# A change to a kernel

A Trainium2 kernel in raw Bass. Each change is traced through the code before it is run; then its result is given, and at the end why.

## The inputs

The reference program's inputs, by name, type and shape:

~~~text
x: float32 [16, 256, 256]
ctx_1024: float32 [16, 256, 256]
L0_xattn_gamma_media: float32 [256]
L0_xattn_beta_media: float32 [256]
L0_xattn_gamma_lat: float32 [256]
L0_xattn_beta_lat: float32 [256]
L0_xattn_Wq: float32 [256, 1024]
L0_xattn_bq: float32 [1024]
L0_xattn_Wkv: float32 [256, 2048]
L0_xattn_bkv: float32 [2048]
L0_xattn_Wo: float32 [1024, 256]
L0_xattn_bo: float32 [256]
L0_ffn_W1: float32 [1024, 256]
L0_ffn_b1: float32 [1024]
L0_ffn_W2: float32 [256, 1024]
L0_ffn_b2: float32 [256]
L0_ffn_scale: float32 []
L1_xattn_Wq_w: float32 [256, 256]
L1_xattn_Wq_b: float32 [256]
L1_xattn_Wk_w: float32 [256, 256]
L1_xattn_Wk_b: float32 [256]
L1_xattn_Wv_w: float32 [256, 256]
L1_xattn_Wv_b: float32 [256]
L1_ffn_Wg: float32 [8, 256, 256]
L1_ffn_Wu: float32 [8, 256, 256]
L1_ffn_Wd: float32 [8, 256, 256]
L1_ffn_Wr: float32 [256, 8]
L1_ffn_temperature: float32 [1]
~~~

## The kernel

This version passes the check below. Parts that the changes do not touch are left out, as marked.

~~~python
import concourse.bass as bass
from concourse import mybir
from contextlib import ExitStack
from dataclasses import dataclass
from typing import Any, Callable
F32 = mybir.dt.float32
F32R = mybir.dt.float32r
ACT = mybir.ActivationFunctionType
ALU = mybir.AluOpType
AX = mybir.AxisListType
P = 128
B = 16
S = 256
D = 256
# ... lines 15 to 17 left out
def f32(ap):
    return ap.bitcast(F32)
class Region:
    def __init__(self, nc, start, size):
        self.nc, self.start, self.top, self.end = nc, start, start, start + size
    def over(self):
        return Region(self.nc, self.start, self.end - self.start)
    def put(self, name, shape, dt=F32, raw=False, odd=None):
        size = 4
        for n in shape[1:]:
            size *= n
        if odd is not None:
            self.top = (self.top - 64 * odd + 127) // 128 * 128 + 64 * odd
        assert self.top + size <= self.end, (name, self.top + size - self.end)
        t = self.nc.alloc_sbuf_tensor_at(name, shape, dt, offset=self.top)
        r = self.nc.alloc_sbuf_tensor_at(name + "_raw", shape, F32, offset=self.top) if raw else None
        self.top += (size + 31) // 32 * 32
# ... lines 35 to 44 stand in the diff
            start += size
@dataclass
class Beside:
    early: Callable
# ... lines 49 to 63 left out
class Order:
    def __init__(self, names, first, before=None, step=0, turn=None):
        self.names, self.first, self.before = names, first, before
        self.step, self.turn = step, turn
# ... lines 68 to 71 left out
    def done(self, name, i):
        if name in self.names[:i]:
            return self.at(len(self.names[:i]) - 1 - self.names[:i][::-1].index(name)) + 1
        back = self.before.index_from_end(name)
        return self.at(-back) + 1
    def index_from_end(self, name):
        return self.names[::-1].index(name) + 1
def latent_attention(nc, ctx, mem, x, ctx_in, x1, g_media, b_media, g_lat, b_lat, Wq, bq, Wkv, bkv, Wo, bo):
    H = 8
    DH = Wq.shape[1] // H
    INNER = H * DH
    KT = 2 * ST
    SK = KT * P
    QSCALE = float(DH) ** -0.5
    RING = 4
    HALF = INNER // 2
    def slot(h, prev, nxt):
# ... lines 89 to 99 left out
        return out + [("T", h, 0), ("T", h, 1)]
    def last_slot(h):
# ... lines 102 to 110 left out
        return out + [("T", h, 0), ("T", h, 1)]
# ... lines 112 to 123 left out
    last = Order(turn_fills(True, False) + [("O", H - 1)], tail_first, Order(loop_names, 0))
    def sem(name):
        return ctx.enter_context(nc.semaphore("a_" + name))
    of = mem.of
    low = of["small"]
# ... lines 129 to 163 left out
    PARTS = ("V0", "K0", "Q0", "V1", "K1", "Q1", "O0", "O1")
    w_in = {part: sem(f"w_in_{part}") for part in PARTS}
    affine_in, c_small, bo_in = sem("affine_in"), sem("c_small"), sem("bo_in")
    consts = sem("consts")
    w_hi, w_lo, bq_ready = sem("w_hi"), sem("w_lo"), sem("bq_ready")
    ring_full, ring_hi, ring_lo = sem("ring_full"), sem("ring_hi"), sem("ring_lo")
    in_x, in_c, in_res = sem("in_x"), sem("in_c"), sem("in_res")
    dve_step, pool_step, took = sem("dve_step"), sem("pool_step"), sem("took")
    var_ready, rstd_ready = sem("var_ready"), sem("rstd_ready")
    ln_ready, lnT_ready, aff_ready, kv_ready = sem("ln_ready"), sem("lnT_ready"), sem("aff_ready"), sem("kv_ready")
    kv_hi = sem("kv_hi")
    sim_full, max_ready, exp_done, inv_ready, prob_ready = (
        sem(n) for n in ("sim_full", "max_ready", "exp_done", "inv_ready", "prob_ready"))
    wo_full, res_ready, x1_ready, x1_out = sem("wo_full"), sem("res_ready"), sem("x1_ready"), sem("x1_out")
# ... lines 178 to 197 left out
    def sync(sp, other):
        def load(part):
# ... lines 200 to 205 left out
            sp.dma_start(weight_part(part)[0], w).then_inc(w_in[part], 16)
# ... lines 207 to 240 left out
    def gpsimd(pool, other):
        def take(s, value):
            pool.wait_ge(s, value)
            pool.sem_inc(took, 1)
# ... lines 245 to 247 left out
        nc.gpsimd.affine_select(out=ident[:], in_=ident[:], compare_op=ALU.not_equal, fill=1.0, base=0,
                                pattern=[[-1, P]], channel_multiplier=1).then_inc(consts, 1)
# ... lines 250 to 260 left out
        def bias_residual(b, prev):
# ... lines 262 to 264 left out
            nc.gpsimd.tensor_tensor(x_res[:], x_res[:], bo_b[:].unsqueeze(1).to_broadcast([P, ST, D]),
                                    ALU.add).then_inc(res_ready, 1)
# ... lines 267 to 289 left out
    def scalar(act, other):
# ... lines 291 to 297 left out
        def weights_high(part):
            act.wait_ge(w_in[part], 16)
            raw, high, _ = weight_part(part)
            nc.scalar.activation(high, raw, ACT.Copy, scale=QSCALE if part[0] == "Q" else 1.0).then_inc(w_hi, 1)
# ... lines 302 to 308 left out
        nc.scalar.activation(bq_s[:], bq_raw[:], ACT.Copy, scale=QSCALE).then_inc(bq_ready, 1)
        act.wait_ge(bq_ready, 1)
        def high_half(order, i):
# ... lines 312 to 323 left out
            elif name[0] == "V":
                nc.scalar.activation(vh[h // KT][:, h % KT, :], bank[:], ACT.Copy).then_inc(ring_hi, 1)
            elif name[0] == "T":
                nc.scalar.activation(pth[:, :, name[2] * P:(name[2] + 1) * P],
                                     bank[:].rearrange("p (k q) -> p k q", k=KT), ACT.Copy).then_inc(ring_hi, 1)
# ... lines 329 to 372 left out
    def vector(dve, other):
        def take(s, value):
            dve.wait_ge(s, value)
            dve.sem_inc(took, 1)
        def norm_stats(b, k):
            src = (c_in, x_in, x_ln)[k]
# ... lines 379 to 389 left out
        def norm_apply(b, k):
            src, dst = ((c_in, c_ln), (x_in, x_ln), (x_ln, x_ln2))[k]
# ... lines 392 to 421 left out
        def low_half(order, i):
# ... lines 423 to 426 left out
            if name[0] == "K":
                nc.vector.scalar_tensor_tensor(ktl[:, h % 2], bank[:], bkv_s[:, 0, h:h + 1], f32(kth[:, h % 2]),
                                               ALU.add, ALU.subtract).then_inc(ring_lo, 1)
# ... lines 430 to 438 left out
            elif name[0] == "T":
                cols = slice(name[2] * P, (name[2] + 1) * P)
                nc.vector.tensor_tensor(ptl[:, :, cols], bank[:].rearrange("p (k q) -> p k q", k=KT),
                                        f32(pth[:, :, cols]), ALU.subtract).then_inc(ring_lo, 1)
            else:
                nc.vector.scalar_tensor_tensor(otl[:, h], bank[:, 0:S], bkv_s[:, 1, h:h + 1], f32(oth[:, h]),
                                               ALU.add, ALU.subtract).then_inc(ring_lo, 1)
# ... lines 446 to 457 left out
        def residual(b):
# ... lines 459 to 461 left out
            nc.vector.tensor_tensor(x_out[:].rearrange("p t d -> p (t d)"), ps_x[:],
                                    x_res[:].rearrange("p t d -> p (t d)"), ALU.add).then_inc(x1_ready, 1)
# ... lines 464 to 517 left out
    def tensor(pe, other):
# ... lines 519 to 542 left out
        def fill(order, i, b):
# ... lines 544 to 548 left out
            if name[0] == "K":
                cols = slice(h * DH, (h + 1) * DH)
                last = product(bank[:], range(DC), lambda c: wkh[:, c, cols], lambda c: wkl[:, c, cols],
                               lambda c: kvh[:, c, :], lambda c: kvl[:, c, :])
            elif name[0] == "Q":
                for j in range(2):
                    cols = slice((2 * h + j) * DH, (2 * h + j + 1) * DH)
                    last = product(bank[:, j * S:(j + 1) * S], range(DC), lambda c: wqh[:, c, cols],
                                   lambda c: wql[:, c, cols], lambda c: kvh[:, c, S:], lambda c: kvl[:, c, S:])
            elif name[0] == "V":
                rows = slice(h % KT * P, (h % KT + 1) * P)
                cols = slice(h // KT * HALF, (h // KT + 1) * HALF)
                last = product(bank[:], range(DC), lambda c: kvh[:, c, rows], lambda c: kvl[:, c, rows],
                               lambda c: wvh[:, c, cols], lambda c: wvl[:, c, cols])
            elif name[0] == "T":
# ... lines 564 to 568 left out
            else:
                pe.wait_ge(ring_lo, order.done(("T", h, ST - 1), i))
                cols = slice(h % KT * DH, (h % KT + 1) * DH)
                last = product(bank[:, 0:S], range(KT), lambda k: vh[h // KT][:, k, cols],
                               lambda k: vl[h // KT][:, k, cols], lambda k: pth[:, k, :], lambda k: ptl[:, k, :])
            last.then_inc(ring_full, 1)
        def project_out(b, order, i, t):
            if t == 0:
                pe.wait_ge(ring_lo, order.done(("O", H - 1), i))
            q = slice(t * P, (t + 1) * P)
# ... lines 579 to 582 left out
        pe.wait_ge(consts, 1)
# ... lines 584 to 625 left out
    def fill_count(h, name):
        at = sum(len(last_slot(k)) for k in range(h))
        return last.at(at + last.names[at:].index(name)) + 1
    names = ("consts", "kv_ready", "x1_ready", "x1_out", "ring_full", "ring_lo", "sim_full", "exp_done", "wo_full", "took")
    sems = dict(zip(names, (consts, kv_ready, x1_ready, x1_out, ring_full, ring_lo, sim_full, exp_done, wo_full, took)))
    return FirstHalf(sync, gpsimd, scalar, vector, tensor, ident, mhalf, (ring, sim, ps_c, ps_x), sems, fill_count)
# ... lines 632 to 638 stand in the diff
    A4 = D // NL
    GOLDEN_CENTER = 1.0 / 2.718281828459045
    GOLDEN_LOWER = 0.5 - 0.2876820724517809
    GOLDEN_UPPER = 0.5
    QSCALE = float(D) ** -0.5
    BANK = {("H", 0): 0, ("H", 1): 1, ("H", 2): 2, ("H", 3): 3, "Y0": 0, "Y1": 1, "V": 2, "B": 0,
            "Q": 1, "S": 3, "T": 0, "A": 2, "O": 1, "C": 3, "R": 0}
    def sem(name):
        return ctx.enter_context(nc.semaphore("b_" + name))
    of = {name: region if name == "low" else region.over() for name, region in mem.of.items()}
    def put(region, name, shape, dt=F32, raw=False, odd=None):
        return of[region].put("b_" + name, shape, dt, raw, odd)
    w1h, (w1_raw, w1l) = put("low", "w1h", [P, DC, HID], F32R, odd=1), put(
        "low", "w1l", [P, DC, HID], F32R, raw=True, odd=1)
# ... lines 653 to 659 stand in the diff
    row_eps, row_rstd = put("low", "row_eps", [ROWS, 1]), put("low", "row_rstd", [ROWS, 1])
    b2_b, bv_b = put("low", "b2_b", [P, D]), put("low", "bv_b", [P, D])
    b1_s = put("low", "b1_s", [P, HC])
    bqk_raw, bqk = put("low", "bqk_raw", [P, 2, DC]), put("low", "bqk", [P, 2, DC, 2], F32R)
    sums, shift = put("low", "sums", [P, 3]), put("low", "shift", [P, 1])
# ... lines 665 to 667 left out
    index = put("low", "index", [P, E])
    stats, mv = put("low", "stats", [P, ST, 6]), put("low", "mv", [P, ST, 2])
    rows = put("low", "rows", [P, 11, ST])
    veps, rstd, nmax, rsum, rinv, wsum, fsum, none_in, some_in, row_shift, peak = (rows[:, n, :] for n in range(11))
    ident, mhalf = first.ident, first.mhalf
    x1_s, ln = put("inputs", "x1_s", [P, ST, D]), put("inputs", "ln", [P, ST, D])
    xth, xtl = (put("inputs", n, [P, DC, S], F32R, odd=0) for n in ("xth", "xtl"))
    gel = [put("inputs", "gel", [P, ST * S])[:]]
    pr = put("inputs", "pr", [P, ST, S])
    gel.append(pr[:].rearrange("p t s -> p (t s)"))
    x2_s = put("inputs", "x2_s", [P, ST, D])
    HROW = S + 16
    hh, hl = (put("w_values", n, [P, HC, HROW], F32R, odd=0) for n in ("hh", "hl"))
    Q, V, PT = (slice(n, n + 3, 2) for n in (1, 4, 5))
    mh, (wk_raw, ml) = put("w_queries", "mh", [P, DC, D], F32R, odd=1), put("w_queries", "ml", [P, DC, D], F32R, raw=True,
                                                                        odd=1)
    wvh, (wv_raw, wvl) = put("w_queries", "wvh", [P, DC, D], F32R, odd=1), put(
        "w_queries", "wvl", [P, DC, D], F32R, raw=True, odd=1)
    cth, (wq_raw, ctl) = put("w_queries", "cth", [P, DC, S], F32R, odd=0), put(
        "w_queries", "ctl", [P, DC, S], F32R, raw=True, odd=0)
    once = {"K": (wk_raw, mh, ml), "Q": (wq_raw, cth, ctl), "V": (wv_raw, wvh, wvl)}
    v_b, rt = put("w_queries", "v_b", [P, D]), put("w_queries", "rt", [P, S])
    wr = put("w_queries", "wr", [P, DC, P], F32R)
# ... lines 691 to 704 left out
        raw, low = put(HOME[e], f"wel{e}", [P, 3, DC, D], F32R, raw=True, odd=1)
# ... lines 706 to 711 left out
    OWN = {("H", 0): ps_c, ("H", 1): ps_x, ("H", 2): ps_c, ("H", 3): ps_x, "Y0": ps_c, "Y1": ps_x, "A": ps_c,
           "M": ps_c, "UV": ps_x, "B": ps_x, "V": ps_c, "Q": ps_x, "S": ps_c, "T": ps_x, "O": ps_x}
    def bank(n, name):
        return OWN[name] if isinstance(n, int) and n == 0 and name in OWN else ring[BANK[name]]
    small_in = sem("small_in")
    w1_in, w2_in, wqkv_in = sem("w1_in"), sem("w2_in"), sem("wqkv_in")
    expert_in = [sem(f"expert_in{e}") for e in range(E)]
    warm_hi, warm_lo = sem("warm_hi"), sem("warm_lo")
# ... lines 720 to 727 stand in the diff
    consts = sem("consts")
    def of_each(what, names):
        return {n: sem(f"{what}_{n if isinstance(n, str) else n[0] + str(n[1])}") for n in names}
    full = of_each("full", [n for n in BANK if n not in ("Y0", "Y1")])
    hi = of_each("hi", [n for n in BANK if n not in ("Y0", "Y1", "O")])
    lo = of_each("lo", [n for n in BANK if n not in ("Y0", "Y1")])
    x1_in, x1_biased, x2_ready, x2_biased = (sem(n) for n in ("x1_in", "x1_biased", "x2_ready", "x2_biased"))
    y_full = sem("y_full")
    ct_in, ct_hi, ct_lo = sem("ct_in"), sem("ct_hi"), sem("ct_lo")
    stats_ready, var_ready, rstd_ready, ln_ready, veps_ready = (
        {w: sem(f"{n}_{w}") for w in "ABC"}
        for n in ("stats_ready", "var_ready", "rstd_ready", "ln_ready", "veps_ready"))
    gel_ready, max_ready = sem("gel_ready"), sem("max_ready")
    gate_full, up_full, silu_done, he_ready, he_hi, he_lo, down_full, acc_ready = (
        sem(n) for n in ("gate_full", "up_full", "silu_done", "he_ready", "he_hi", "he_lo", "down_full", "acc_ready"))
    sig_ready, dist_ready, exps_ready, wts_ready = (
        sem(n) for n in ("sig_ready", "dist_ready", "exps_ready", "wts_ready"))
    route_step = sem("route_step")
    took = first.sems["took"]
    out_done = sem("out_done")
# ... lines 748 to 756 left out
    def w2_rows(tile):
        return tile[:, 0:W2ROW * HC].rearrange("p (c z) -> p c z", z=W2ROW)[:, :, 0:D]
    def w_piece(w, q, tile):
# ... lines 760 to 762 left out
        return w2_rows(tile).rearrange("p (m two) d -> p two m d", two=2)[:, a, :, b * 2 * A4:(b + 1) * 2 * A4]
    W = {"1": (w1_raw, w1h, w1l), "2": (w2_raw, w2h, w2l)}
    def rank_one(w, q, k):
        a, b = divmod(q, 2)
# ... lines 767 to 773 stand in the diff
    WARM_AT = {2: 0, 3: 1, 4: 2, 5: 2, 6: 3, 7: 4}
    def warm_in(slot):
        return [e for e, s in WARM_AT.items() if s == slot]
    x1_t = x1.rearrange("b (t p) d -> b p t d", p=P)
    out_t = out.rearrange("b (t p) d -> b p t d", p=P)
    x1_r = x1.rearrange("b (g r) d -> b g r d", r=ROWS)[:, 0]
    z_t, z_two = z, z.rearrange("b (r two) d -> b two r d", two=2)
    ct_t = ctxT.rearrange("b (c p) s -> b p c s", p=P)
    def sync(sp):
        def take(s, value):
            sp.wait_ge(s, value)
            sp.sem_inc(took, 1)
        def rows_load(n):
# ... lines 787 to 794 stand in the diff
            for c in range(DC):
                sp.dma_start(odd_raw[:, c, :], z_two[n, 1][:, c * P:(c + 1) * P].rearrange("r p -> p r"),
                             allow_slow_non_contiguous=True).then_inc(spread_in, 16)
        def experts_in(e):
            for j, w in enumerate((Wg[e], Wu[e], Wd[e])):
                sp.dma_start(we_raw[e][:, j], w.rearrange("(c p) d -> p c d", p=P)).then_inc(expert_in[e], 16)
        def early(h):
            for dst, src in ((b1_s[:], b1), (bqk_raw[:, 0, :], bq), (bqk_raw[:, 1, :], bk)):
                sp.dma_start(dst, src).then_inc(small_in, 16)
            for dst, src in ((b2_b, b2), (bv_b, bv)):
                sp.dma_start(dst[:], src.to_broadcast([P, D])).then_inc(small_in, 16)
            sp.dma_start(lscale[:], scale.to_broadcast([P, 1])).then_inc(small_in, 16)
# ... lines 807 to 813 left out
        def beside(h, done):
# ... lines 815 to 819 left out
            if done == "input":
                take(lo["H", 2], 1)
# ... lines 822 to 825 left out
                take(x2_ready, 1)
# ... lines 827 to 832 left out
                sp.wait_ge(first.sems["ring_full"], first.fill_count(7, ("T", 7, 1)))
# ... lines 834 to 841 left out
        def rest():
            sp.sem_inc(out_done, 16)
            def turn(t, chain, more, more2, warm):
                if more2:
                    rows_load(t + 2)
                if more:
                    take(ct_lo, t + 1)
                    sp.dma_start(ct_raw[:], ct_t[t + 1]).then_inc(ct_in, 16)
                    take(x2_ready, t + 1)
                    sp.dma_start(x1_s[:], x1_t[t + 1]).then_inc(x1_in, 16)
                if more2:
                    rows_spread(t + 2)
                take(acc_ready, t * E + 2)
# ... lines 855 to 858 left out
    def gpsimd(pool):
        def take(s, value):
            pool.wait_ge(s, value)
            pool.sem_inc(took, 1)
        def rstd_of(n, w):
            take(var_ready[w], n + 1)
            nc.gpsimd.tensor_scalar(veps[:], mv[:, :, 1], EPS, 1.0, ALU.add, ALU.mult).then_inc(veps_ready[w], 1)
            pool.wait_ge(veps_ready[w], n + 1)
            nc.gpsimd.tensor_tensor(rstd[:], veps[:], mhalf[:], ALU.pow).then_inc(rstd_ready[w], 1)
        def bias_x1(n):
            pool.wait_ge(ln_ready["A"], n + 1)
            nc.gpsimd.tensor_tensor(x1_s[:], x1_s[:], b2_b[:].unsqueeze(1).to_broadcast([P, ST, D]), ALU.add)\
                .then_inc(x1_biased, 1)
        def bias_x2(n):
            pool.wait_ge(ln_ready["B"], n + 1)
            nc.gpsimd.tensor_tensor(x2_s[:], x2_s[:], bv_b[:].unsqueeze(1).to_broadcast([P, ST, D]),
                                    ALU.add).then_inc(x2_biased, 1)
# ... lines 876 to 879 left out
        def rows_rstd(n):
            take(row_step, n * 2 + 2)
            nc.gpsimd.tensor_scalar(row_eps[:], row_mv[:, 1:2], EPS, 1.0, ALU.add, ALU.mult).then_inc(row_rstd_step, 1)
            pool.wait_ge(row_rstd_step, n * 2 + 1)
            nc.gpsimd.tensor_tensor(row_rstd[:], row_eps[:], mhalf[0:ROWS, 0:1], ALU.pow).then_inc(row_rstd_step, 1)
        def odd_scaled(n):
            take(spread_in, n * 48 + 48)
            nc.gpsimd.tensor_scalar(odd[:], odd_raw[:], lscale, 1.0, ALU.mult, ALU.mult).then_inc(odd_ready, 1)
            take(odd_ready, n + 1)
        def update(n, w, q):
            if n > 0:
                take(full["H", 3] if w == "1" else y_full, n if w == "1" else n * ST)
            for k in range(2):
                part, row, by = rank_one(w, q, k)
                last = nc.gpsimd.tensor_scalar(part, row, by, 1.0, ALU.mult, ALU.mult)
            last.then_inc(w_made[w], 1)
# ... lines 896 to 907 stand in the diff
            nc.gpsimd.tensor_tensor(low, raw, f32(high), ALU.subtract).then_inc(w_lo[w], 1)
        def expert_low(e):
            for j in range(3):
                pool.wait_ge(warm_hi, 3 * e + 3)
                pool.wait_ge(warm_lo, 3 * e + j)
                raw, dh, dl = expert_piece(e, j)
                nc.gpsimd.tensor_tensor(dl, raw, f32(dh), ALU.subtract).then_inc(warm_lo, 1)
        def early(h):
            if h == 4:
# ... lines 917 to 923 stand in the diff
                rows_rstd(0)
            if h == 3:
                odd_scaled(0)
                update(0, "1", 0)
                update(0, "1", 1)
            if h == 4:
                update(0, "1", 2)
                update(0, "1", 3)
                weights_added(0, "1")
            if h == 5:
                rows_rstd(1)
                update(0, "2", 0)
                update(0, "2", 1)
            if h == 6:
                update(0, "2", 2)
                update(0, "2", 3)
                weights_added(0, "2")
            if h == 7:
                weight_low(0, "1", 0)
                weight_low(0, "1", 1)
        def beside(h, done):
            if (h, done) == (0, "begin"):
                rstd_of(0, "A")
            if (h, done) == (0, "probs"):
                weight_low(0, "1", 2)
                weight_low(0, "1", 3)
                bias_x1(0)
            if (h, done) == (1, "probs"):
                for q in range(4):
                    weight_low(0, "2", q)
            if (h, done) == (2, "probs"):
                odd_scaled(1)
            if (h, done) == (3, "probs"):
# ... lines 957 to 963 stand in the diff
                nc.gpsimd.tensor_copy(bk_wide, f32(bqk[:, 1]).unsqueeze(3).to_broadcast([P, DC, 2, P]))\
                    .then_inc(consts, 1)
                update(1, "1", 0)
                update(1, "1", 1)
            if (h, done) == (4, "begin"):
                rstd_of(0, "B")
            if (h, done) == (4, "probs"):
# ... lines 971 to 974 left out
                update(1, "1", 2)
                update(1, "1", 3)
                weights_added(1, "1")
                update(1, "2", 0)
            if (h, done) == (5, "probs"):
                bias_x1(1)
                for q in range(1, 4):
                    update(1, "2", q)
                weights_added(1, "2")
            if (h, done) == (6, "probs"):
                rows_rstd(2)
            if (h, done) == (7, "probs"):
                rstd_of(0, "C")
                for q in range(4):
                    weight_low(1, "1", q)
        def rest():
            def turn(t, chain, more, more2, warm):
                if more:
                    odd_scaled(t + 1)
# ... lines 994 to 1015 stand in the diff
        def update(n, w, q):
            act.wait_ge(odd_ready, n + 1)
            if w == "1":
                act.wait_ge(full["H", 3], n)
            else:
                act.wait_ge(y_full, n * ST)
            for k in range(2):
                part, row, by = rank_one(w, q, k)
# ... lines 1024 to 1032 stand in the diff
            nc.scalar.activation(high[:], raw[:], ACT.Copy).then_inc(wqkv_hi, 1)
        def folded_high():
            act.wait_ge(m_full, 2)
            nc.scalar.activation(mh[:], halves(OWN["M"]), ACT.Copy, scale=QSCALE).then_inc(wqkv_hi, 1)
# ... lines 1037 to 1042 left out
        def expert_high(e, j):
            act.wait_ge(expert_in[e], 3 * 16)
            raw, high, _ = expert_piece(e, j)
            nc.scalar.activation(high, raw, ACT.Copy).then_inc(warm_hi, 1)
        def context_high(t):
            act.wait_ge(ct_in, t * 16 + 16)
            raw = gel[0].rearrange("p (c s) -> p c s", c=DC) if isinstance(t, int) and t == 0 else ct_raw[:]
            nc.scalar.activation(cth[:], raw, ACT.Copy).then_inc(ct_hi, 1)
# ... lines 1051 to 1053 left out
        def hidden_high(i, e):
            act.wait_ge(he_ready, i * E + e + 1)
            nc.scalar.activation(heh[:, e % 2].rearrange("p c s -> p (c s)"), act_e[:, e % 2, :], ACT.Copy)\
                .then_inc(he_hi, 1)
        def gelu_high(t, n):
# ... lines 1059 to 1066 left out
            act.wait_ge(gel_ready, t * (HC // 2) + n + 1)
            nc.scalar.activation(hh[:, 2 * n:2 * n + 2, 0:S], gel[n % 2].rearrange("p (c s) -> p c s", c=2),
                                 ACT.Copy).then_inc(hi["H", n], 1)
        def copy_high(n, name, dst):
            act.wait_ge(full[name], n + 1)
            nc.scalar.activation(dst, halves(bank(n, name)), ACT.Copy).then_inc(hi[name], 1)
# ... lines 1073 to 1089 left out
        def r_copy(t):
            act.wait_ge(full["R"], 2 * t + 1)
            nc.scalar.activation(rt[:], ring[BANK["R"]][:, 0:S], ACT.Copy).then_inc(hi["R"], 1)
        def tanh_high(t):
            act.wait_ge(lo["R"], t + 1)
            nc.scalar.activation(sig[:], dist[:], ACT.Tanh, scale=thalf[:, 0:1]).then_inc(hi["R"], 1)
        def routing_exps(t):
            act.wait_ge(dist_ready, t + 1)
            nc.scalar.activation(wz[:], dist[:], ACT.Exp, scale=-1.0 / 0.1).then_inc(exps_ready, 1)
            nc.scalar.activation(fb[:], dist[:], ACT.Exp, scale=-1.0 / 0.3).then_inc(exps_ready, 1)
        def early(h):
            if h == 7:
                act.wait_ge(small_in, 16 * 8)
# ... lines 1103 to 1108 stand in the diff
        def beside(h, done):
            if (h, done) == (0, ("V", 5)):
                act.wait_ge(w_ready, 4)
                copy_high(0, "A", xth[:])
                for q in range(4):
                    weight_high(0, "2", q)
# ... lines 1115 to 1118 left out
            if (h, done) == (1, ("T", 1, 1)):
# ... lines 1120 to 1124 left out
            if (h, done) == (3, ("T", 3, 1)):
# ... lines 1126 to 1132 left out
            if (h, done) == (4, ("T", 4, 1)):
# ... lines 1134 to 1138 left out
            if (h, done) == (5, ("T", 5, 1)):
                softmax_exps(0)
            if (h, done) == (6, ("O", 5)):
                copy_high(0, "T", hh[:, PT, 0:S])
# ... lines 1143 to 1148 stand in the diff
                for j in range(3):
                    expert_high(0, j)
            if (h, done) == (8, ("O", 7)):
                for q in range(4):
                    weight_high(1, "2", q)
# ... lines 1154 to 1160 left out
        def rest():
            def turn(t, chain, more, more2, warm):
                i = t - 1
                def experts(slot):
                    for e in warm_in(slot) if warm else ():
# ... lines 1166 to 1177 left out
                experts(1)
                silu(i, 2)
                if chain:
                    context_high(t)
# ... lines 1182 to 1200 stand in the diff
                    row_shift_sums(t)
# ... lines 1202 to 1236 stand in the diff
                    weight_high(t + 1, "2", 2)
                    weight_high(t + 1, "2", 3)
                if chain:
                    tanh_high(t)
            sections_of(act, turn)
        return Beside(early, ahead, beside, rest)
    def vector(dve):
        def take(s, value):
            dve.wait_ge(s, value)
            dve.sem_inc(took, 1)
        def norm_stats(n, w, src):
            for k in range(ST):
                last = nc.vector.bn_stats(stats[:, k, :], src[:, k, :])
            last.then_inc(stats_ready[w], 1)
            take(stats_ready[w], n + 1)
# ... lines 1252 to 1254 left out
        def norm_apply(n, w, src):
            dve.wait_ge(rstd_ready[w], n + 1)
            for k in range(ST):
                last = nc.vector.tensor_scalar(ln[:, k, :], src[:, k, :], mv[:, k, 0:1], rstd[:, k:k + 1],
                                               ALU.subtract, ALU.mult)
            last.then_inc(ln_ready[w], 1)
        def rows_stats(n):
            dve.wait_ge(rows_in, n * 16 + 16)
            nc.vector.bn_stats(row_stats[:], first_rows[:]).then_inc(row_step, 1)
            take(row_step, n * 2 + 1)
            nc.vector.bn_aggr(row_mv[:], row_stats[:]).then_inc(row_step, 1)
        def rows_apply(n):
            dve.wait_ge(row_rstd_step, n * 2 + 2)
            nc.vector.tensor_scalar(first_rows[:], first_rows[:], row_mv[:, 0:1], row_rstd[:], ALU.subtract, ALU.mult)\
                .then_inc(rows_ready, 1)
        def weight_low(n, w, q):
            dve.wait_ge(w_hi[w], n * 4 + q + 1)
            raw, high, low = (w_piece(w, q, tile) for tile in W[w])
            nc.vector.tensor_tensor(low, raw, f32(high), ALU.subtract).then_inc(w_lo[w], 1)
# ... lines 1274 to 1277 left out
        def folded_biases():
            dve.wait_ge(m_full, 1)
            nc.vector.tensor_scalar(v_b[:], OWN["UV"][:, 0:D], QSCALE, None, ALU.mult)
            nc.vector.tensor_reduce(sums[:], OWN["UV"][:, D:D + 6].rearrange("p (n z) -> p n z", z=2), AX.X, ALU.add)\
# ... lines 1282 to 1289 left out
        def expert_low(e, j):
            dve.wait_ge(warm_hi, 3 * e + j + 1)
            if e > 1:
                dve.wait_ge(warm_lo, 3 * e + j)
            raw, dh, dl = expert_piece(e, j)
            nc.vector.tensor_tensor(dl, raw, f32(dh), ALU.subtract).then_inc(warm_lo, 1)
# ... lines 1296 to 1308 left out
        def weigh(i, e):
# ... lines 1310 to 1315 left out
            for k in range(ST):
                last = nc.vector.scalar_tensor_tensor(acc[:, k, :], ps_d[e % 2][:, k * D:(k + 1) * D],
                                                      wts[:, k, e:e + 1], (x2_s if e == 0 else acc)[:, k, :],
                                                      ALU.mult, ALU.add)
# ... lines 1320 to 1372 left out
        def distances(t):
            dve.wait_ge(hi["R"], 2 * t + 2)
            nc.vector.tensor_scalar(sig[:], sig[:], 0.5, 0.5, ALU.mult, ALU.add).then_inc(sig_ready, 1)
# ... lines 1376 to 1442 left out
        def beside(h, done):
# ... lines 1444 to 1455 left out
            if (h, done) == (1, ("T", 1, 1)):
# ... lines 1457 to 1461 left out
            if (h, done) == (3, ("T", 3, 1)):
# ... lines 1463 to 1476 left out
            if (h, done) == (4, ("T", 4, 1)):
# ... lines 1478 to 1482 left out
            if (h, done) == (5, ("T", 5, 1)):
# ... lines 1484 to 1487 left out
            if (h, done) == (6, ("O", 5)):
                copy_low(0, "T", hl[:, PT, 0:S], hh[:, PT, 0:S])
            if (h, done) == (6, ("T", 6, 1)):
                copy_low(1, "A", xtl[:], xth[:])
                rows_apply(2)
            if (h, done) == (7, ("T", 7, 1)):
                third_residual(0)
                norm_stats(0, "C", x2_s)
                for j in range(2):
                    expert_low(0, j)
            if (h, done) == (8, ("O", 7)):
                norm_apply(0, "C", x2_s)
                expert_low(0, 2)
            if (h, done) == (8, "residual"):
                copy_low(0, "C", xcl[:], xch[:])
                for j in range(3):
                    expert_low(1, j)
# ... lines 1505 to 1508 left out
                for q in range(4):
                    weight_low(1, "2", q)
        def rest():
            def turn(t, chain, more, more2, warm):
# ... lines 1513 to 1521 stand in the diff
                        gelu_low(t, n)
                    if n + 1 < 4:
                        routing(i, n + 1)
# ... lines 1525 to 1527 left out
                    context_low(t)
                hidden_low(i, 2)
                if chain:
# ... lines 1531 to 1539 stand in the diff
                hidden_low(i, 3)
                if chain:
                    copy_low(t, "V", hl[:, V, 0:S], hh[:, V, 0:S])
# ... lines 1543 to 1551 stand in the diff
                hidden(i, 4)
                hidden_low(i, 4)
                if chain:
                    queries_low(t)
                weigh(i, 3)
                if more2:
                    rows_stats(t + 2)
                if more:
# ... lines 1560 to 1563 left out
                if warm:
                    for j in range(3):
                        expert_low(6, j)
# ... lines 1567 to 1571 left out
                if chain:
                    copy_low(t, "T", hl[:, PT, 0:S], hh[:, PT, 0:S])
                if warm:
                    for j in range(3):
                        expert_low(7, j)
                hidden(i, 6)
# ... lines 1578 to 1583 stand in the diff
                weigh(i, 5)
# ... lines 1585 to 1604 stand in the diff
    def tensor(pe):
        def product(out, parts, left_h, left_l, right_h, right_l):
            for n, part in enumerate(parts):
                lh, ll, rh, rl = left_h(part), left_l(part), right_h(part), right_l(part)
# ... lines 1609 to 1619 left out
        def h_fill(t, n):
            cd = halves(bank(t, ("H", n)))
            for k in range(2):
                cols = slice((2 * n + k) * P, (2 * n + k + 1) * P)
                last = product(cd[:, k, :], range(DC), lambda c: w1h[:, c, cols], lambda c: w1l[:, c, cols],
                               lambda c: xth[:, c, :], lambda c: xtl[:, c, :])
            last.then_inc(full["H", n], 1)
        def y_fill(t, k):
            q = slice(k * P, (k + 1) * P)
            product(bank(t, f"Y{k}")[:, 0:D], range(HC), lambda c: hh[:, c, q], lambda c: hl[:, c, q],
                    lambda c: w2_rows(w2h)[:, c, :], lambda c: w2_rows(w2l)[:, c, :]).then_inc(y_full, 1)
        def fold():
# ... lines 1632 to 1642 left out
            for k in range(DC):
                cols = slice(k * P, (k + 1) * P)
                last = product(cd[:, k, :], range(DC), lambda c: cth[:, c, cols], lambda c: ctl[:, c, cols],
                               lambda c: mh[:, c, :], lambda c: ml[:, c, :])
            last.then_inc(m_full, 1)
        def q_fill(t):
            cd = halves(bank(t, "Q"))
            for k in range(DC):
                cols = slice(k * P, (k + 1) * P)
                last = product(cd[:, k, :], range(DC), lambda c: mh[:, c, cols], lambda c: ml[:, c, cols],
                               lambda c: xth[:, c, :], lambda c: xtl[:, c, :])
            last.then_inc(full["Q"], 1)
        def v_fill(t):
            cd = halves(bank(t, "V"))
            for k in range(ST):
                q = slice(k * P, (k + 1) * P)
# ... lines 1659 to 1661 left out
        def s_fill(t):
            cd = halves(bank(t, "S"))
            for k in range(ST):
                q = slice(k * P, (k + 1) * P)
# ... lines 1666 to 1668 left out
        def t_fill(t):
            pe.wait_ge(hi["S"], t + 1)
            cd = halves(bank(t, "T"))
# ... lines 1672 to 1674 left out
            last.then_inc(full["T"], 1)
        def o_fill(t):
            pe.wait_ge(lo["T"], t + 1)
            cd = halves(bank(t, "O"))
            for k in range(ST):
                q = slice(k * P, (k + 1) * P)
# ... lines 1681 to 1695 left out
        def into(ps, w, e):
            for k in range(2):
                cols = slice(k * P, (k + 1) * P)
# ... lines 1699 to 1722 left out
        def beside(h, done):
# ... lines 1724 to 1745 left out
            if (h, done) == (4, ("K", 6)):
                pe.wait_ge(x2_ready, 1)
                pe.wait_ge(wqkv_lo, 3)
                pe.wait_ge(consts, 4)
# ... lines 1750 to 1783 left out
        def rest():
            pe.wait_ge(first.sems["x1_ready"], B)
            def turn(t, chain, more, more2, warm):
# ... lines 1787 to 1843 left out
                if more:
# ... lines 1845 to 1893 left out
def kernel(x, ctx_1024, L0_xattn_gamma_media, L0_xattn_beta_media, L0_xattn_gamma_lat, L0_xattn_beta_lat, L0_xattn_Wq,
           L0_xattn_bq, L0_xattn_Wkv, L0_xattn_bkv, L0_xattn_Wo, L0_xattn_bo, L0_ffn_W1, L0_ffn_b1, L0_ffn_W2,
           L0_ffn_b2, L0_ffn_scale, L1_xattn_Wq_w, L1_xattn_Wq_b, L1_xattn_Wk_w, L1_xattn_Wk_b, L1_xattn_Wv_w,
           L1_xattn_Wv_b, L1_ffn_Wg, L1_ffn_Wu, L1_ffn_Wd, L1_ffn_Wr, L1_ffn_temperature):
    import numpy as np
    import concourse.bacc as bacc
    from concourse.bass_utils import run_bass_kernel_spmd
    def arr(a):
        return np.asarray(a)
    def cols(a):
# ... lines 1904 to 1920 stand in the diff
        arrays["in_" + name] = a
        aps[name] = nc.dram_tensor("in_" + name, a.shape, mybir.dt.from_np(a.dtype), kind="ExternalInput").ap()
    out = nc.dram_tensor("out_x", (B, S, D), F32, kind="ExternalOutput").ap()
# ... lines 1924 to 1928 left out
~~~

## The check

Each version is built for the chip and then run in the instruction-level simulator with its race detector on. The run must end, and the outputs must be finite and agree with the reference within bounds. A version can fail by a data race, a semaphore race, a deadlock, NaN or inf, wrong values, a read of memory that it has not written, or a refusal by the build. The simulator fills memory that was never written with NaN and refuses most reads of bytes that still belong to an earlier tile. The race detector takes semaphore waits and drains, with what follows from them, as order. Queue order serves between TensorE's matmuls and transposes, except in the row-tile case below; on another engine it does not order a compute instruction's write after an earlier compute instruction's read, whatever the distance. It also counts as data races, when nothing orders them, two engines on one PSUM bank and 32-partition quadrant, reads included; two matmuls from different row tiles of one tiling mode into one bank and quadrant; and two Pool instructions in which different Q7 cores both read or both write the same 16 partitions, the cores being counted from each operand's start partition. A wait on an engine's compute instruction covers its earlier compute instructions. Most reads of SBUF or PSUM bytes last written under another tensor's name are refused, padding included.

## Change 1, to the kernel above

~~~diff
--- before.py
+++ after.py
@@ -35,10 +35,10 @@
         return (r, t) if raw else t
 KB = 1024
 class Memory:
-    SIZES = (("low", 50688 - 1024), ("small", 1664), ("inputs", 14 * KB), ("w_values", 17 * KB), ("w_queries", 16 * KB + 128),
+    SIZES = (("low", 50688), ("small", 1664), ("inputs", 14 * KB), ("w_values", 17 * KB), ("w_queries", 16 * KB + 128),
              ("values0", 16 * KB + 128), ("w_keys", 24 * KB + 128), ("scores", 24 * KB + 128),
              ("values1", 48 * KB + 128), ("probs", 8 * KB), ("rows", 4 * KB))
-    def __init__(self, nc, start=2176):
+    def __init__(self, nc, start=1152):
         self.of = {}
         for name, size in self.SIZES:
             self.of[name] = Region(nc, start, size)
@@ -632,7 +632,7 @@
 W2ROW = D + 16
 def ffn_attention_experts(nc, ctx, mem, first, x1, z, ctxT, out, W1T, b1, W2T, b2, scale, Wq, bq, Wk, bk, WvT, bv, Wg, Wu,
                           Wd, Wr, temp):
-    HID = W1T.shape[1]
+    HID = W1T.shape[2]
     HC = HID // P
     E = Wg.shape[0]
     NL = 4
@@ -653,7 +653,7 @@
     w2h, (w2_raw, w2l) = put("low", "w2h", [P, W2ROW * HC], F32R, odd=1), put(
         "low", "w2l", [P, W2ROW * HC], F32R, raw=True, odd=1)
     ROWS = 32
-    first_rows = put("low", "first_rows", [ROWS, D])
+    first_rows, turned_rows = put("low", "first_rows", [ROWS, D]), put("low", "turned_rows", [ROWS, D])
     even_b, odd_raw, odd = put("low", "even_b", [P, 2 * NL, D]), put("low", "odd_raw", [P, DC, 2 * NL]), put(
         "low", "odd", [P, DC, 2 * NL])
     row_stats, row_mv = put("low", "row_stats", [ROWS, 6]), put("low", "row_mv", [ROWS, 2])
@@ -720,8 +720,8 @@
     w_misc, w_ready = sem("w_misc"), sem("w_ready")
     w_in = {"1": w1_in, "2": w2_in}
     w_made, w_hi, w_lo = ({w: sem(f"{n}_{w}") for w in "12"} for n in ("w_made", "w_hi", "w_lo"))
-    rows_in, row_step, row_rstd_step, rows_ready, rows_out, spread_in, odd_ready = (sem(n) for n in (
-        "rows_in", "row_step", "row_rstd_step", "rows_ready", "rows_out", "spread_in", "odd_ready"))
+    rows_in, row_step, row_rstd_step, rows_ready, rows_turned, rows_out, spread_in, odd_ready = (sem(n) for n in (
+        "rows_in", "row_step", "row_rstd_step", "rows_ready", "rows_turned", "rows_out", "spread_in", "odd_ready"))
     wqkv_hi, wqkv_lo = sem("wqkv_hi"), sem("wqkv_lo")
     m_full, uv_step = sem("m_full"), sem("uv_step")
     shift_in, shift_ready = sem("shift_in"), sem("shift_ready")
@@ -767,7 +767,7 @@
         i, piece = 2 * b + k, w_piece(w, q, W[w][0])
         if w == "1":
             return piece[:, k * D:(k + 1) * D], even_b[:, i, :], odd[:, a, i:i + 1]
-        return (piece[:, :, k * A4:(k + 1) * A4], even_b[:, NL + i, :].rearrange("p (a m) -> p m a", m=NL),
+        return (piece[:, :, k * A4:(k + 1) * A4], even_b[:, NL + i, :].rearrange("p (m a) -> p m a", m=NL),
                 odd[:, a, NL + i:NL + i + 1])
     def expert_piece(e, j):
         return [w[e][:, j].rearrange("p c d -> p (c d)") for w in (we_raw, weh, wel)]
@@ -787,8 +787,11 @@
             sp.dma_start(first_rows[:], x1_r[n]).then_inc(rows_in, 16)
         def rows_spread(n):
             take(rows_ready, n + 1)
-            sp.dma_start(z_t[n], first_rows[1:1 + 4 * NL, :]).then_inc(rows_out, 16)
-            take(rows_out, n * 16 + 16)
+            sp.dma_start(z_t[n, 0:2 * NL], first_rows[1:1 + 2 * NL, :]).then_inc(rows_out, 16)
+            sp.dma_start(z_two[n, 1, NL:2 * NL], first_rows[2 + 2 * NL:2 + 4 * NL:2, :]).then_inc(rows_out, 16)
+            take(rows_turned, n + 1)
+            sp.dma_start(z_two[n, 0, NL:2 * NL], turned_rows[1 + 2 * NL:1 + 4 * NL:2, :]).then_inc(rows_out, 16)
+            take(rows_out, n * 48 + 48)
             if not (isinstance(n, int) and n == 0):
                 take(w_made["2"], n * 4)
             sp.dma_start(even_b[:], z_two[n, 0].unsqueeze(0).to_broadcast([P, 2 * NL, D])).then_inc(spread_in, 16)
@@ -896,12 +899,10 @@
         def weights_added(n, w):
             take(w_made[w], n * 4 + 4)
             if w == "1":
-                dst, src = w1_raw[:], W1T.rearrange("(c p) n -> p c n", p=P)
+                dst, src = w1_raw[:].rearrange("p c n -> p (c n)"), W1T.rearrange("p c n -> p (c n)")
             else:
-                dst, src = w2_rows(w2_raw), W2T.rearrange("(c p) d -> p c d", p=P)
-            half = dst.shape[1] // 2
-            for c in (slice(0, half), slice(half, 2 * half)):
-                pool.dma_start(dst[:, c], src[:, c], accum_op=ALU.add).then_inc(w_in[w], 16)
+                dst, src = w2_raw[:], W2T.rearrange("p c d -> p (c d)")
+            pool.dma_start(dst, src, accum_op=ALU.add).then_inc(w_in[w], 16)
         def weight_low(n, w, q):
             take(w_hi[w], n * 4 + q + 1)
             raw, high, low = (w_piece(w, q, tile) for tile in W[w])
@@ -917,7 +918,10 @@
                 for e in range(E):
                     last = nc.gpsimd.memset(index[:, e:e + 1], float(e))
                 last.then_inc(consts, 1)
-                pool.wait_ge(consts, 1)
+                for c in range(HC):
+                    last = nc.gpsimd.memset(f32(w2_raw[:, c * W2ROW + D:(c + 1) * W2ROW]), 0.0)
+                last.then_inc(consts, 1)
+                pool.wait_ge(consts, 2)
                 pool.wait_ge(small_in, 16 * 8)
         def ahead(h):
             if h == 1:
@@ -957,7 +961,7 @@
                 pool.wait_ge(first.sems["ring_full"], first.fill_count(2, ("Q", 3)))
                 nc.gpsimd.memset(f32(wr[:]), 0.0).then_inc(consts, 1)
                 pool.wait_ge(w_ready, 4)
-                pool.wait_ge(consts, 2)
+                pool.wait_ge(consts, 3)
                 nc.gpsimd.tensor_copy(wr[:, :, 0:2 * E].rearrange("p c (z e) -> p c z e", z=2), f32(wr_two[:]))\
                     .then_inc(consts, 1)
                 pool.wait_ge(full["H", 3], 1)
@@ -994,22 +998,24 @@
                 if warm:
                     expert_low(2)
                     expert_low(3)
+                    expert_low(4)
                 if chain:
                     rstd_of(t, "B")
+                if more:
+                    weights_added(t + 1, "1")
+                if chain:
                     row_shifts(t)
                     bias_x2(t)
-                if more:
-                    weights_added(t + 1, "1")
+                if warm:
+                    expert_low(5)
+                if more:
                     rstd_of(t + 1, "A")
+                    weights_added(t + 1, "2")
                     bias_x1(t + 1)
                     if more2:
                         rows_rstd(t + 2)
-                    weights_added(t + 1, "2")
                 if chain:
                     rstd_of(t, "C")
-                if more:
-                    for q in range(4):
-                        weight_low(t + 1, "1", q)
             sections_of(pool, turn)
         return Beside(early, ahead, beside, rest)
     def scalar(act):
@@ -1024,9 +1030,13 @@
                 last = nc.scalar.activation(part, row, ACT.Copy, scale=by)
             last.then_inc(w_made[w], 1)
         def weight_high(n, w, q):
-            act.wait_ge(w_in[w], n * 32 + 32)
+            act.wait_ge(w_in[w], n * 16 + 16)
             raw, high, _ = (w_piece(w, q, tile) for tile in W[w])
             nc.scalar.activation(high, raw, ACT.Copy).then_inc(w_hi[w], 1)
+        def rows_in_order(n):
+            act.wait_ge(rows_ready, n + 1)
+            nc.scalar.activation(turned_rows[:].rearrange("r (m a) -> r m a", m=NL),
+                                 first_rows[:].rearrange("r (a m) -> r m a", m=NL), ACT.Copy).then_inc(rows_turned, 1)
         def attention_weight_high(name):
             act.wait_ge(wqkv_in, 3 * 16)
             raw, high, _ = once[name]
@@ -1103,6 +1113,10 @@
                 nc.scalar.activation(bqk[:, :, :, 0], bqk_raw[:], ACT.Copy).then_inc(w_misc, 1)
                 nc.scalar.activation(wr_two[:, :, 0, :], wr_raw[:], ACT.Copy).then_inc(w_misc, 1)
         def ahead(h):
+            if h == 3:
+                rows_in_order(0)
+            if h == 7:
+                rows_in_order(1)
             if h >= 6:
                 weight_high(0, "1", 2 * h - 12)
                 weight_high(0, "1", 2 * h - 11)
@@ -1143,6 +1157,7 @@
             if (h, done) == (6, ("T", 6, 1)):
                 copy_high(1, "A", xth[:])
             if (h, done) == (7, ("O", 6)):
+                rows_in_order(2)
                 for q in range(4):
                     weight_high(1, "1", q)
             if (h, done) == (7, ("T", 7, 1)):
@@ -1182,19 +1197,19 @@
                 hidden_high(i, 2)
                 experts(2)
                 if more:
-                    update(t + 1, "1", 0)
-                    update(t + 1, "1", 1)
+                    for q in range(4):
+                        update(t + 1, "1", q)
                 silu(i, 3)
                 hidden_high(i, 3)
                 if chain:
                     copy_high(t, "V", hh[:, V, 0:S])
                 experts(3)
                 if more:
-                    update(t + 1, "1", 2)
+                    update(t + 1, "2", 0)
                 if chain:
                     copy_high(t, "B", xth[:])
                 if more:
-                    update(t + 1, "1", 3)
+                    update(t + 1, "2", 1)
                 silu(i, 4)
                 hidden_high(i, 4)
                 if chain:
@@ -1202,35 +1217,35 @@
                     queries_high(t)
                 experts(4)
                 if more:
-                    update(t + 1, "2", 0)
-                    update(t + 1, "2", 1)
+                    update(t + 1, "2", 2)
+                    update(t + 1, "2", 3)
                 silu(i, 5)
                 if chain:
                     softmax_exps(t)
                 hidden_high(i, 5)
                 if more:
-                    update(t + 1, "2", 2)
-                    update(t + 1, "2", 3)
+                    weight_high(t + 1, "1", 0)
+                    weight_high(t + 1, "1", 1)
                 if chain:
                     copy_high(t, "T", hh[:, PT, 0:S])
                 silu(i, 6)
                 hidden_high(i, 6)
                 if more:
                     copy_high(t + 1, "A", xth[:])
-                    weight_high(t + 1, "1", 0)
-                    weight_high(t + 1, "1", 1)
+                    weight_high(t + 1, "1", 2)
+                    weight_high(t + 1, "1", 3)
                 silu(i, 7)
                 hidden_high(i, 7)
                 if more:
-                    weight_high(t + 1, "1", 2)
+                    weight_high(t + 1, "2", 0)
                 if chain:
                     c_high(t)
                 if more:
-                    weight_high(t + 1, "1", 3)
-                    weight_high(t + 1, "2", 0)
                     weight_high(t + 1, "2", 1)
                 if chain:
                     r_copy(t)
+                if more2:
+                    rows_in_order(t + 2)
                     silu(t, 0)
                     hidden_high(t, 0)
                 if more:
@@ -1513,9 +1528,10 @@
                 i = t - 1
                 hidden(i, 1)
                 routing(i, 0)
+                if chain and not warm:
+                    weight_low(t, "2", 2)
                 hidden_low(i, 1)
                 if chain and not warm:
-                    weight_low(t, "2", 2)
                     weight_low(t, "2", 3)
                 for n in range(HC // 2):
                     if chain:
@@ -1531,9 +1547,6 @@
                     second_residual(t)
                     norm_stats(t, "B", x2_s)
                 weigh(i, 1)
-                if warm:
-                    for j in range(3):
-                        expert_low(4, j)
                 if chain:
                     norm_apply(t, "B", x2_s)
                 hidden(i, 3)
@@ -1543,9 +1556,6 @@
                 weigh(i, 2)
                 if chain:
                     copy_low(t, "B", xtl[:], xth[:])
-                if warm:
-                    for j in range(3):
-                        expert_low(5, j)
                 if more:
                     dve.wait_ge(x1_in, t * 16 + 32)
                     norm_stats(t + 1, "A", x1_s)
@@ -1578,6 +1588,8 @@
                 if chain:
                     third_residual(t)
                     norm_stats(t, "C", x2_s)
+                if more:
+                    weight_low(t + 1, "1", 0)
                 hidden_low(i, 6)
                 if more:
                     copy_low(t + 1, "A", xtl[:], xth[:])
@@ -1585,20 +1597,28 @@
                 if chain:
                     norm_apply(t, "C", x2_s)
                 hidden(i, 7)
+                if more:
+                    weight_low(t + 1, "1", 1)
                 hidden_low(i, 7)
+                if more:
+                    weight_low(t + 1, "1", 2)
                 if chain:
                     copy_low(t, "C", xcl[:], xch[:])
                 if more2:
                     rows_apply(t + 2)
                 weigh(i, 6)
                 weigh(i, 7)
+                if more:
+                    weight_low(t + 1, "1", 3)
                 if chain:
                     hidden(t, 0)
                     scores_sum(t)
+                if more:
+                    weight_low(t + 1, "2", 0)
+                if chain:
                     hidden_low(t, 0)
                     distances(t)
                 if more:
-                    weight_low(t + 1, "2", 0)
                     weight_low(t + 1, "2", 1)
             sections_of(dve, turn)
         return Beside(early, ahead, beside, rest)
@@ -1904,17 +1924,20 @@
         return arr(a).reshape(-1, P).T
     def row(a):
         return arr(a).reshape(1, -1)
+    def padded(a):
+        chunks = arr(a).reshape(-1, P, a.shape[1]).transpose(1, 0, 2)
+        return np.pad(chunks, ((0, 0), (0, 0), (0, W2ROW - a.shape[1])))
     group_a = dict(
         g_media=cols(L0_xattn_gamma_media), b_media=cols(L0_xattn_beta_media), g_lat=cols(L0_xattn_gamma_lat),
         b_lat=cols(L0_xattn_beta_lat), Wq=arr(L0_xattn_Wq), bq=cols(L0_xattn_bq), Wkv=arr(L0_xattn_Wkv),
         bkv=arr(L0_xattn_bkv).reshape(2, -1, P).transpose(2, 0, 1), Wo=arr(L0_xattn_Wo), bo=row(L0_xattn_bo))
     group_b = dict(
-        W1T=arr(L0_ffn_W1).T, b1=cols(L0_ffn_b1), W2T=arr(L0_ffn_W2).T, b2=row(L0_ffn_b2), scale=row(L0_ffn_scale),
+        W1T=arr(L0_ffn_W1).T.reshape(-1, P, L0_ffn_W1.shape[0]).transpose(1, 0, 2), b1=cols(L0_ffn_b1), W2T=padded(arr(L0_ffn_W2).T), b2=row(L0_ffn_b2), scale=row(L0_ffn_scale),
         Wq1=arr(L1_xattn_Wq_w), bq1=cols(L1_xattn_Wq_b), Wk1=arr(L1_xattn_Wk_w), bk1=cols(L1_xattn_Wk_b),
         WvT=arr(L1_xattn_Wv_w).T, bv1=row(L1_xattn_Wv_b), Wg=arr(L1_ffn_Wg), Wu=arr(L1_ffn_Wu), Wd=arr(L1_ffn_Wd),
         Wr=arr(L1_ffn_Wr), temp=row(L1_ffn_temperature))
     tokens = dict(x=arr(x), ctx_in=arr(ctx_1024), ctxT=arr(ctx_1024).transpose(0, 2, 1))
-    nc = bacc.Bacc("TRN2", target_bir_lowering=False, num_devices=1, dynamic_dma_scratch_size=2048)
+    nc = bacc.Bacc("TRN2", target_bir_lowering=False, num_devices=1, dynamic_dma_scratch_size=1024)
     arrays, aps = {}, {}
     for name, a in {**tokens, **group_a, **group_b}.items():
         a = np.ascontiguousarray(a)
~~~

### Trace

1. The hunks, in order.
 - Memory: `low` grows 1024 bytes and `start` drops from 2176 to 1152.
 - `HID` is read from axis 2.
 - `turned_rows` [32, 256] is added in `low`, with semaphore `rows_turned`.
 - `rank_one` for w "2" reads `(m a)`.
 - `rows_spread` uses three stores and waits 48 per trip.
 - `weights_added` uses one accumulating DMA, padding included.
 - Pool `early` zeroes the padding of `w2_raw` with one more `consts` increment; one Pool wait goes from 2 to 3.
 - Pool `rest` is reordered and takes `expert_low(4)` and `expert_low(5)`; it drops its `weight_low`.
 - `weight_high` waits 16 per trip, and `rows_in_order` is new on ScalarE.
 - ScalarE `rest`: updates and weight halves move, and `rows_in_order(t + 2)` is inserted under `if more2`.
 - VectorE `rest`: experts 4 and 5 leave, and `weight_low` for "1" arrives.
 - Host: W1T and W2T are relaid, and the scratch goes to 1024.

2. Does the space fit? The old end of `low` is 2176 + 49664 = 51840; the new end is 1152 + 50688 = 51840. Later regions stay put. `turned_rows` takes 32-partition rows of 1024 bytes, exactly the growth. The start still lies 128 bytes above the scratch size (1152 − 1024, as 2176 − 2048). The sum closes.

3. Are the row stores right? Z row r comes from `first_rows[1 + r]`. The first store covers rows 0..7. The second takes source partitions 10, 12, 14, 16, which are z rows 9, 11, 13, 15, and `z_two[n, 1, 4:8]` names those rows. The third takes 9, 11, 13, 15 of `turned_rows` for z rows 8, 10, 12, 14. Those are the even rows for W2, which `even_b[:, NL + i]` then reads in turned order `(m a)`, matching the ScalarE copy. Three increments of 16 make 48 per trip, and only the full 48 is waited on. This closes.

4. Is `turned_rows` overwritten while a store still reads it? The third store finishes before `take(rows_out, n * 48 + 48)`. In `rest`, the next `rows_load` follows on the sync queue, and `rows_ready` for the next trip follows that load through VectorE. ScalarE waits `rows_ready >= n + 1` before writing. The same chain protects `first_rows`. The early load calls are left out, so only the `rest` order is closed by the printed lines.

5. Are the W2 padding and accumulating DMA sound? Pool zeroes columns 256..271 of each of the 8 chunks of `w2_raw` and waits `consts >= 2`. `update` fills the other columns, `take(w_made[w], n * 4 + 4)` precedes the DMA, and host padding is zero, so padding stays 0. The DMA is issued from Pool, where the Trainium skill places accumulating DMAs. `w_in` gets 16 per trip and `weight_high` waits `n * 16 + 16`. `weight_low` writes only columns 0..255 of the shared bytes, so the padding keeps its `raw` name. This closes.

6. Does the extra `consts` increment reach every waiter? Pool's increments are now index 1, padding 2, `wr` zero 3, `wr` copy 4, `bk_wide` 5. Pool's wait moved to 3. TensorE, under `(4, ("K", 6))`, still has `pe.wait_ge(consts, 4)`. That used to cover `bk_wide` and now covers only the `wr` copy. The shapes suggest `bk_wide` feeds the fold into `OWN["UV"]`, but the call and its operands are left out, as is any other wait that might order it. This is a probable race, not provable from the printed lines.

7. Do the moved experts on Pool block anything? `expert_low(4)` waits `warm_hi >= 15`. ScalarE reaches that in `experts(2)`, after `hidden_high(i, 2)`, which needs VectorE's `hidden(i, 2)`. VectorE's printed wait on Pool here, `norm_apply(t, "B", x2_s)`, comes after `hidden_low(i, 2)` and `weigh(i, 1)`. No cycle is visible. `weights_added(t + 1, "1")` needs the four updates right after `experts(2)`, ahead of `silu(i, 3)`. This closes.

8. What does the insertion at the end of ScalarE's turn do to its neighbours? Before: `if chain:` held `r_copy(t)`, `silu(t, 0)` and `hidden_high(t, 0)`. After, the text reads `if chain: r_copy(t)`, then `if more2: rows_in_order(t + 2)`, with `silu(t, 0)` and `hidden_high(t, 0)` at the inner indent. They now belong to `more2`. Is there a turn with `chain` but not `more2`? `more2` guards `rows_load(t + 2)`, so with B = 16 it must be false at t = 14 and t = 15, while both tokens still have a chain.

9. Turns by hand. At t = 1 and in a middle turn, t = 8, all flags hold and expert 0 runs. At t = 14 ScalarE issues `r_copy(14)`, skips both calls, issues the remaining `weight_high(15, "2", ...)` and then `tanh_high(14)`, which has `act.wait_ge(lo["R"], t + 1)`, that is 15.

10. Who raises `lo["R"]` to 15? VectorE's order under `chain` is `hidden(t, 0)`, `scores_sum(t)`, `weight_low`, `hidden_low(t, 0)`, `distances(t)`. `distances` waits `hi["R"] >= 2 * t + 2` = 30, the increment made by `tanh_high` itself, so the `lo["R"]` that frees `tanh_high` has to come before it, in `scores_sum`. That stands behind `hidden(14, 0)`, whose body is left out; it consumes the silu of expert 0, for which `silu_done` exists. The next silu on ScalarE is in turn 15, behind `tanh_high(14)`. VectorE waits for ScalarE and ScalarE for VectorE.

11. Could an unseen form of the wait in `hidden` rescue it? Even if VectorE went on, the `he_hi` increment of `hidden_high(14, 0)` is gone, and again at t = 15, so the consumer of `heh` would come up short for good. At the last trip no later silu makes up the count.

12. Weighing. The missing `silu(t, 0)` and `hidden_high(t, 0)` follow from the printed indentation on every schedule and stall turn 14. The `consts` threshold of 4 could be reported earlier as a race on `bk_wide`, but its reader and other orders are not printed. The forecast is a hang between ScalarE and VectorE near the end of the run, with the `bk_wide` race as the main rival.

Verdict before the run: it deadlocks (chance of passing: 3 in 100).

### Result

The version was refused by the build.

~~~text
AssertionError: dma_start(accum_op=add): each DMA descriptor would accumulate 2176 source elements, over the DGE compute engine's limit of 2048 (NEURON_ISA_TPB_DMA_MAX_CCE_ELEMENT); on TRN2 such a descriptor aborts, hangs or returns wrong sums. Pass max_dma_last_dim=8192 (bytes) or smaller to split the rows.
  line 182, in sections_of: body(Order(loop_names, tail_first - F, Order(loop_names, 0)), B - 2, True, True)
  line 288, in turn: other.ahead(h)
  line 944, in ahead: weights_added(0, "2")
  line 905, in weights_added: pool.dma_start(dst, src, accum_op=ALU.add).then_inc(w_in[w], 16)
~~~

## Trying a fix

The message refuses the W2 call, reached from `weights_added(0, "2")`. The change made `dst, src` flat rows with padding included: `W2ROW * HC` = 272 * 8 = 2176 elements, 8704 bytes, against a limit of 2048 elements. The old halves of 256-element pieces stayed below it. W1, 2 * 1024 = 2048, sits exactly on the limit. The repair must split each row while keeping one DMA and one increment of 16; the argument named by the message does so without restoring the halves. Two faults from the trace are mended too. Step 8 holds: `silu(t, 0)` and `hidden_high(t, 0)` must stand under `chain`. Step 6's count holds: `bk_wide` is now increment 5, so the TensorE wait of 4 falls short, a likely race.

~~~diff
--- before.py
+++ after.py
@@ -903,5 +903,5 @@
             else:
                 dst, src = w2_raw[:], W2T.rearrange("p c d -> p (c d)")
-            pool.dma_start(dst, src, accum_op=ALU.add).then_inc(w_in[w], 16)
+            pool.dma_start(dst, src, accum_op=ALU.add, max_dma_last_dim=8192).then_inc(w_in[w], 16)
         def weight_low(n, w, q):
             take(w_hi[w], n * 4 + q + 1)
@@ -1247,4 +1247,5 @@
                 if more2:
                     rows_in_order(t + 2)
+                if chain:
                     silu(t, 0)
                     hidden_high(t, 0)
@@ -1767,5 +1768,5 @@
                 pe.wait_ge(x2_ready, 1)
                 pe.wait_ge(wqkv_lo, 3)
-                pe.wait_ge(consts, 4)
+                pe.wait_ge(consts, 5)
                 fold()
             if (h, done) == (4, ("O", 3)):
~~~

Rows of 8704 bytes split under the 8192-byte cap, and the pieces name each element once; W1's 8192 bytes fit unsplit. One completion of 16 still meets `n * 16 + 16`. Turns 14 and 15 regain expert 0, and TensorE waits for all five Pool increments. The risks are how the builder divides 2176 elements, whether more descriptors fit the 1024 scratch, and left-out early loads of `first_rows`. A pass is more likely than not. Chance of passing: 70 in 100.

The patched version passed the check.

The run confirms that the split rows build and give correct values; the patched version was not run on a chip. The patch cures the fault and keeps the single flat DMA, giving up only the single unsplit run per partition for W2. It also restores the `chain` guard and raises TensorE's wait to 5. Neither was tested alone, and the `bk_wide` race rests on left-out readers, so both remain unproven by a failing run.

## Why change 1 failed

The limit agrees with the Trainium skill's DMA page, which puts the maximum element count of the inline add unit at 2048 on trn2. Before the change, `w2_rows(w2_raw)` skipped the 16 padding columns, so each contiguous run of W2 had 256 elements, and the split over `half` gave each W1 copy one chunk of 1024. Shorter descriptors are what the rule asks for.

On a chip. The build refuses this version, so no program exists and nothing reaches a chip.

The trace in hindsight. Step 5 went wrong. It ended "This closes" after checking the issuing engine, the padding and the counts, but never the size of a descriptor. It had both factors, 8 chunks and columns up to 271. Removing the split over `half` and the gaps left by `w2_rows` should have raised the question.

Steps 8 to 11 read the lost `if chain:` correctly, and the patched version restores that guard. One clause of step 9 is false, though nothing rests on it: `warm` cannot hold at t = 8, because `weight_low(t, "2", 2)` and `weight_low(t, "2", 3)` stand under `chain and not warm` on VectorE. The hang was not run, since the build stopped first; step 12 ranked it first without testing the build.

Step 6 counted rightly that `bk_wide` became the fifth `consts` increment while TensorE waited for 4. The patched version waits for 5, which covers `bk_wide` again. That race is likely and was not run.

To carry over. When an accumulating DMA is flattened so that gaps or a split disappear, multiply out the contiguous run per partition, padding included, and compare it with the 2048-element limit of the DMA's add unit on trn2.
